# A change to a kernel

A Trainium2 kernel in raw Bass. Each change is traced through the code before it is run; then its result is given, and at the end why.

## The inputs

From the reference program:

~~~python
kernel_name = 'mk_vit_tower_postln_d1_tok_img768_r4_eac02f'
~~~

The reference program's inputs, by name, type and shape:

~~~text
x: float32 [16, 96, 96, 3]
L0_tok_W: float32 [768, 192]
L0_tok_b: float32 [192]
L0_attn_w_qkv: float32 [2304, 192]
L0_attn_w_out: float32 [192, 768]
L0_attn_b_out: float32 [192]
L0_attn_scale: float32 [12]
L0_ffn_Wr: float32 [192, 8]
L0_ffn_br: float32 [8]
L0_ffn_Wgu: float32 [8, 192, 384]
L0_ffn_bgu: float32 [8, 384]
L0_ffn_Wd: float32 [8, 192, 192]
L0_ffn_bd: float32 [8, 192]
~~~

## The kernel

This version passes the check below. Parts that the changes do not touch are left out, as marked.

~~~python
import math
import concourse.bass as bass
from concourse import mybir
from contextlib import ExitStack
D = 192
DA, DB = 128, 64
PD, NC = 768, 6
B, SEQ = 16, 36
T = B * SEQ
TH = T // 2
H, DH = 12, 64
NP = H // 2
E, FI = 8, 192
NPAIR = E // 2
NT = 3 * NPAIR
IMG = 3
GRP = IMG * SEQ
SIZES = [GRP] * (B // IMG) + [SEQ * (B % IMG)] * (B % IMG > 0)
OFFS = [GRP * g for g in range(len(SIZES))]
NG = len(SIZES)
NU = 2 * NG
BANK = 512
HB = 3
# ... lines 24 to 27 left out
C_TOKB, C_BOUT, C_SCALE, C_BR, C_BGU, C_IOTA, C_WR, C_BD = 0, 2, 4, 10, 18, 42, 50, 66
C_SMALL = C_BD + D
TD = 96
# ... lines 31 to 35 left out
def vit_layer(nc, xw_in, w_qkv_a, w_qkv_b, w_out, w_gu_a, w_gu_b, w_down, small, out):
# ... lines 37 to 41 left out
    with ctx:
        def sb(name, shape, dt=f32):
            return ctx.enter_context(nc.sbuf_tensor(name, shape, dt))
        def sem(name):
            return ctx.enter_context(nc.semaphore(name))
        def f(ap):
            return ap.bitcast(f32)
# ... lines 49 to 55 left out
        h1T = reg_r[:, 8064:8064 + 3 * T].rearrange("p (k n) -> p k n", k=3)
# ... lines 57 to 59 left out
        V = reg_x[:, 0:NG * PD].rearrange("p (g n) -> p g n", g=NG)
# ... lines 61 to 74 left out
        sm = sb("sm", [128, C_SMALL])
# ... lines 76 to 82 left out
        h1 = sb("h1", [128, 2, D])
        w2T = sb("w2T", [128, T], f32r)
# ... lines 85 to 89 left out
        ident = sb("ident", [128, 128])
# ... lines 91 to 111 left out
        var_e = sb("var_e", [128, 1])
        rstd = sb("rstd", [128, 1])
        lg = sb("lg", [128, 8])
# ... lines 115 to 121 stand in the diff
            return ps[:, bank:bank + 2, 0:TH]
        def two(ap):
            return ap.rearrange("p (a n) -> p a n", a=2)
        s_x = [sem(f"s_x{i}") for i in range(NC)]
        s_piece = [sem(f"s_piece{i}") for i in range(17)]
        (s_small, s_wo, s_out) = [sem(n) for n in ("s_small", "s_wo", "s_out")]
        (s_filler, s_fill, s_sel, s_const, s_smprep, s_smhi, s_xhi, s_xlo, s_whi, s_wlod, s_wlop, s_tok, s_hthi, s_htlo, s_hb,
# ... lines 129 to 135 stand in the diff
                "s_filler s_fill s_sel s_const s_smprep s_smhi s_xhi s_xlo s_whi s_wlod s_wlop s_tok s_hthi s_htlo s_hb "
# ... lines 137 to 143 stand in the diff
        for s in range(3):
            pieces.append([(w_qkv_a[s], 0, 128)])
            pieces.append([(w_qkv_b[s], 0, 64), (w_qkv_b[s], 64, 128)])
# ... lines 147 to 169 left out
        uses += [("v", g) for g in range(2, NG)]
        slot = {use: 2 * (n % 4) for n, use in enumerate(uses)}
# ... lines 172 to 174 left out
                return None
            kind, j = uses[n - 4]
            return {"qk": s_raw, "sum": s_root, "v": s_vev}[kind], j + 1
# ... lines 178 to 184 stand in the diff
        Z0_AT = NT + 4
        def e_bank(n):
            return 3 * (place(n) % 2)
# ... lines 188 to 191 left out
        def _(sp):
            for c in range(NC):
                sp.dma_start(xs[:, c], xw_in[c]).then_inc(s_x[c], 16)
                if c == 0:
                    sp.dma_start(sm[:, :], small).then_inc(s_small, 16)
# ... lines 197 to 208 left out
        def _(pool):
            nc.gpsimd.memset(filler[:, :], 0.0).then_inc(s_filler, 1)
            for t, value in ((ident[:, :], 0.0), (fold[:, :], 0.0), (onehot_f, 0.0), (mask_lf, 0.0),
                             (half[:, :], -0.5), (euler[:, :], math.e), (w2[:, :], 0.0), (mask_rf, MASKED)):
                nc.gpsimd.memset(t, value).then_inc(s_fill, 1)
            pool.wait_ge(s_fill, 8)
            def fill(ap, base, pattern, value, n):
                pool.wait_ge(s_sel, n)
                nc.gpsimd.affine_select(out=ap, in_=ap, compare_op=ALU.not_equal, fill=value, base=base,
                                        pattern=pattern, channel_multiplier=1).then_inc(s_sel, 1)
            nc.gpsimd.affine_select(out=ident[:, :], in_=ident[:, :], compare_op=ALU.not_equal, fill=1.0, base=0,
                                    pattern=[[-1, 128]], channel_multiplier=1).then_inc(s_sel, 1)
            fold3 = fold[:, :].rearrange("p (a n) -> p a n", a=2)
            fill(fold3, 0, [[0, 2], [-1, 64]], 1.0, 1)
            fill(fold3, -64, [[0, 2], [-1, 64]], 1.0, 2)
# ... lines 224 to 231 stand in the diff
                raw = raw_piece(k)
                if k in P_WD:
                    c = 4 * P_WD.index(k)
                    raw = raw.rearrange("p (c n) -> p c n", c=4)
                    nc.gpsimd.tensor_tensor(wd[:, c:c + 4, 256:384], raw[:, :, 0:DA], f(wd[:, c:c + 4, 0:DA]),
                                            ALU.subtract).then_inc(s_wlop, 1)
                    nc.gpsimd.tensor_tensor(wd[:, c:c + 4, 192:256], raw[:, :, DA:D], f(wd[:, c:c + 4, 128:192]),
                                            ALU.subtract).then_inc(s_wlop, 1)
                else:
                    dst = piece_dst(k)
                    if k >= 8:
                        pool.wait_ge(s_v, NG)
                    nc.gpsimd.tensor_tensor(dst[:, 1, :], raw, f(dst[:, 0, :]), ALU.subtract).then_inc(s_wlop, 1)
            def add_square(m):
# ... lines 246 to 248 left out
                nc.gpsimd.tensor_tensor(ss[:, 1], ss[:, 1], sq[:, m % 3], ALU.add).then_inc(s_ssk, 1)
# ... lines 250 to 253 left out
            def k_norm(g):
# ... lines 255 to 259 left out
                nc.gpsimd.tensor_tensor(kk, kk, rnorm[:, 1:2, o:o + n].to_broadcast([128, NP, n]),
                                        ALU.mult).then_inc(s_kn, 1)
            def probs(u):
                n = SIZES[u // 2]
                pool.wait_ge(s_rinv, u + 1)
                pp = Pr[0:n, u % 2, 0:6 * n].rearrange("p (h j) -> p h j", h=6)
                nc.gpsimd.tensor_tensor(pp, pp, rinv[0:n, u % 2, :].unsqueeze(2).to_broadcast([n, 6, n]),
                                        ALU.mult).then_inc(s_p, 1)
            def root(g, n, ve, done):
                pool.wait_ge(ve, g + 1)
                nc.gpsimd.tensor_tensor(rstd[0:n, :], var_e[0:n, :], half[0:n, :], ALU.pow).then_inc(done, 1)
            def gap_exp(g):
                n = SIZES[g]
                pool.wait_ge(s_gap, g + 1)
                nc.gpsimd.tensor_tensor(rt[0:n, 3:4], euler[0:n, :], rt[0:n, 2:3], ALU.pow).then_inc(s_egap, 1)
            def z_root(a):
                pool.wait_ge(s_zve, a + 1)
                nc.gpsimd.tensor_tensor(zrstd[0:TD, a, :], zvar[0:TD, a, :], half[0:TD, :].to_broadcast([TD, 3]),
                                        ALU.pow).then_inc(s_zrstd, 1)
            def act_lo(n):
                pool.wait_ge(s_ahi, n + 1)
                nc.gpsimd.tensor_tensor(acts[:, n % NACT, 1], act_f[:, n % 4], f(acts[:, n % NACT, 0]),
                                        ALU.subtract).then_inc(s_alo, 1)
            w_lo(6)
# ... lines 284 to 307 stand in the diff
                act_lo(n)
                if n == NT + 8:
                    z_root(0)
            z_root(1)
        @block.scalar
        def _(act):
            def x_hi(c):
                act.wait_ge(s_x[c], 16)
                nc.scalar.activation(xw[:, c, 0, :], xs[:, c, :], ACT.Copy).then_inc(s_xhi, 1)
            def w_hi(k):
# ... lines 318 to 323 left out
                else:
                    dst = piece_dst(k)[:, 0, :]
                    if k >= 8:
                        act.wait_ge(s_v, NG)
                nc.scalar.activation(dst, raw, ACT.Copy).then_inc(s_whi, 1)
            act.wait_ge(s_small, 16)
            nc.scalar.activation(small_hi[:, :], sm[:, C_WR:C_SMALL], ACT.Copy).then_inc(s_smhi, 1)
# ... lines 331 to 334 left out
            for t in range(2):
                act.wait_ge(s_tok, t + 1)
                nc.scalar.activation(two(hT[:, t]), halves(4 + 2 * t), ACT.Identity,
                                     bias=sm[:, C_TOKB + t:C_TOKB + t + 1]).then_inc(s_hthi, 1)
            def h_bias(t):
                act.wait_ge(s_htlo, t + 1)
                act.wait_ge(s_smprep, 4)
                nc.scalar.activation(two(hb[:, t]), halves(4 + 2 * t), ACT.Identity,
                                     bias=tbo[:, t:t + 1]).then_inc(s_hb, 1)
# ... lines 344 to 353 left out
            def root(t):
                act.wait_ge(s_fold, t + 1)
                nc.scalar.activation(two(rnorm[:, t]), halves(slot["sum", t]), ACT.Sqrt).then_inc(s_root, 1)
# ... lines 357 to 389 left out
            def exps(u):
                n = SIZES[u // 2]
                act.wait_ge(s_sub, u + 1)
                if u >= 2:
                    act.wait_ge(s_pt, u - 1)
                b = s_bank(u)
                nc.scalar.activation(Pr[0:n, u % 2, 0:6 * n].rearrange("p (b n) -> p b n", b=2),
                                     ps[0:n, b:b + 2, 0:HB * n], ACT.Exp).then_inc(s_e, 1)
            def pt_evac(u):
# ... lines 399 to 402 left out
                nc.scalar.activation(PT[0:n, u % 2, 0:6 * n].rearrange("p (b n) -> p b n", b=2),
                                     ps[0:n, 4:6, 0:HB * n], ACT.Copy).then_inc(s_ptev, 1)
            def o_evac(u):
                g, j = divmod(u, 2)
                n = SIZES[g]
# ... lines 408 to 410 left out
                nc.scalar.activation(oT[:, g % 2, 3 * j:3 * j + 3, 0:n],
                                     ps[:, O_BANK, 0:HB * n].rearrange("p (m n) -> p m n", m=3), ACT.Copy)\
                    .then_inc(s_oev, 1)
            def h1_evac(g):
# ... lines 415 to 425 stand in the diff
                cg = C_BGU + 6 * (c // 3) + c % 3
                act.wait_ge(s_gm, n + 1)
                if n >= 4:
                    act.wait_ge(s_act, n - 3)
                nc.scalar.activation(glu[:, n % 4], ps[:, e_bank(n), 0:TH], ACT.Gelu_apprx_sigmoid,
                                     bias=sm[:, cg:cg + 1]).then_inc(s_glu, 1)
            def act_hi(n):
                act.wait_ge(s_act, n + 1)
                if n >= NACT:
                    act.wait_ge(s_dn, n - NACT + 1)
                nc.scalar.activation(acts[:, n % NACT, 0], act_f[:, n % 4], ACT.Copy).then_inc(s_ahi, 1)
            def z_scale(i):
                act.wait_ge(s_zrstd, 1)
                act.wait_ge(s_znb, 1)
                nc.scalar.activation(res[0:TD, i, :], zs[0:TD, i, :], ACT.Identity, bias=znb[0:TD, i:i + 1],
                                     scale=zrstd[0:TD, 0, i:i + 1]).then_inc(s_res, 1)
            def z_copy(a):
# ... lines 443 to 445 left out
                nc.scalar.activation(zT[:, 0], ps[:, ACC, 0:TH], ACT.Copy).then_inc(s_z, 1)
            def z_evac():
                act.wait_ge(s_zt, 1)
                nc.scalar.activation(zs[0:TD, 0:2, :], ps[0:TD, z_bank(0), 0:2 * D].rearrange("p (i n) -> p i n", i=2),
# ... lines 450 to 464 stand in the diff
                if k >= 6:
# ... lines 466 to 490 stand in the diff
                if n == NT + 3:
                    z_copy(0)
                if n == NT + 4:
# ... lines 494 to 497 left out
            act_hi(2 * NT - 1)
            z_copy(1)
        @block.vector
        def _(dve):
            def x_lo(c):
                dve.wait_ge(s_x[c], 16)
                dve.wait_ge(s_xhi, c)
                nc.vector.tensor_tensor(xw[:, c, 1, :], xs[:, c, :], f(xw[:, c, 0, :]), ALU.subtract).then_inc(s_xlo, 1)
            def w_lo(k):
# ... lines 507 to 509 left out
                nc.vector.tensor_tensor(dst[:, 1, :], raw_piece(k), f(dst[:, 0, :]), ALU.subtract).then_inc(s_wlod, 1)
            nc.vector.memset(small_eps[:, :], NORM_EPS)
            dve.wait_ge(s_small, 16)
            nc.vector.reciprocal(inv_scale[:, :], sm[:, C_SCALE:C_SCALE + NP]).then_inc(s_smprep, 1)
            nc.vector.tensor_scalar_add(bup1[:, :], sm[:, C_BGU:C_BGU + 2 * NT].rearrange(
                "p (s u k) -> p s u k", s=NPAIR, u=2)[:, :, 1], 1.0).then_inc(s_smprep, 1)
            nc.vector.tensor_tensor(tbo[:, :], sm[:, C_TOKB:C_TOKB + 2], sm[:, C_BOUT:C_BOUT + 2],
                                    ALU.add).then_inc(s_smprep, 1)
            dve.wait_ge(s_smhi, 1)
            nc.vector.tensor_tensor(small_lo[:, :], sm[:, C_WR:C_SMALL], f(small_hi[:, :]),
                                    ALU.subtract).then_inc(s_smprep, 1)
# ... lines 521 to 524 left out
            up = slice(64, 128)
            dve.wait_ge(s_hthi, 1)
            nc.vector.scalar_tensor_tensor(out=two(hT[:, 2]), in0=halves(4), scalar=sm[:, C_TOKB:C_TOKB + 1],
                                           in1=two(f(hT[:, 0])), op0=ALU.add, op1=ALU.subtract).then_inc(s_htlo, 1)
            dve.wait_ge(s_hthi, 2)
# ... lines 530 to 536 stand in the diff
            nc.vector.tensor_copy(mask_l[:, :], mask_lf)
            nc.vector.tensor_copy(mask_r[:, :], mask_rf).then_inc(s_const, 1)
            def raw(m):
                dve.wait_ge(s_sq, m + 1)
                if m < NP:
                    nc.vector.tensor_scalar(two(qk[:, m]), halves(slot["qk", m]), inv_scale[:, m:m + 1], None,
                                            ALU.mult).then_inc(s_raw, 1)
                else:
                    nc.vector.tensor_copy(two(qk[:, m]), halves(slot["qk", m])).then_inc(s_raw, 1)
            def add_square(m):
                if m > 1:
                    dve.wait_ge(s_ssq, m - 1)
                nc.vector.tensor_tensor(ss[:, 0], ss[:, 0], sq[:, m % 3], ALU.add).then_inc(s_ssq, 1)
            def first_norm(t):
                dve.wait_ge(s_root, t + 1)
                nc.vector.tensor_scalar_add(rnorm[:, t, 0:GRP], rnorm[:, t, 0:GRP], NORM_EPS).then_inc(s_eps0, 1)
                dve.wait_ge(s_eps0, t + 1)
                nc.vector.reciprocal(rnorm[:, t, 0:GRP], rnorm[:, t, 0:GRP]).then_inc(s_rec0, 1)
            def q_norm(g):
                n, o = SIZES[g], OFFS[g]
                qq = qk[:, 0:NP, o:o + n]
                if g == 0:
                    dve.wait_ge(s_r0, 1)
                    dve.wait_ge(s_raw, NP)
                elif g == 1:
                    dve.wait_ge(s_r, 1)
                nc.vector.tensor_tensor(qq, qq, rnorm[:, 0:1, o:o + n].to_broadcast([128, NP, n]),
                                        ALU.mult).then_inc(s_qn, 1)
# ... lines 565 to 601 left out
            def sum_recip(u):
                n = SIZES[u // 2]
                dve.wait_ge(s_e, u + 1)
                nc.vector.reduce_sum(psum_e[0:n, u % 2, :], Pr[0:n, u % 2, 0:6 * n].rearrange("p (h j) -> p h j", h=6),
                                     X).then_inc(s_sum, 1)
                dve.wait_ge(s_sum, u + 1)
                if u >= 2:
                    dve.wait_ge(s_p, u - 1)
                nc.vector.reciprocal(rinv[0:n, u % 2, :], psum_e[0:n, u % 2, :]).then_inc(s_rinv, 1)
# ... lines 611 to 617 left out
            def ln1_stats(g):
                n = SIZES[g]
# ... lines 620 to 622 left out
                statistics(g, ps[0:n, L_BANK, 0:D], s_st, s_mv, s_ve)
            def ln1(g):
                n = SIZES[g]
                dve.wait_ge(s_rstd, g + 1)
                if g >= 2:
                    dve.wait_ge(s_ht, g - 1)
                nc.vector.tensor_scalar(h1[0:n, g % 2, 0:D], ps[0:n, L_BANK, 0:D], mv[0:n, 0:1], rstd[0:n, 0:1],
                                        ALU.subtract, ALU.mult).then_inc(s_h1, 1)
# ... lines 631 to 677 stand in the diff
                dve.wait_ge(s_um, n + 1)
                if n >= 4:
                    dve.wait_ge(s_act, n - 3)
                nc.vector.tensor_scalar(upw[:, n % 4], ps[:, b + 1, 0:TH], bup1[:, c:c + 1], LIMIT + 1,
                                        ALU.add, ALU.min).then_inc(s_u, 1)
                if n >= 1:
                    expert_act(n - 1)
                dve.wait_ge(s_bm, n + 1)
                dve.wait_ge(s_u, n + 1)
                nc.vector.scalar_tensor_tensor(out=upw[:, n % 4], in0=upw[:, n % 4], scalar=1.0 - LIMIT,
                                               in1=ps[:, b + 2, 0:TH], op0=ALU.max, op1=ALU.mult).then_inc(s_b, 1)
            def expert_act(n):
# ... lines 690 to 693 left out
                nc.vector.scalar_tensor_tensor(out=act_f[:, n % 4], in0=glu[:, n % 4], scalar=GLU_LIMIT,
                                               in1=upw[:, n % 4], op0=ALU.min, op1=ALU.mult).then_inc(s_act, 1)
            def act_lo(n):
                dve.wait_ge(s_ahi, n + 1)
                nc.vector.tensor_tensor(acts[:, n % NACT, 1], act_f[:, n % 4], f(acts[:, n % NACT, 0]),
                                        ALU.subtract).then_inc(s_alod, 1)
# ... lines 700 to 719 left out
            def ln2_scale(a):
                dve.wait_ge(s_zrstd, a + 1)
                dve.wait_ge(s_res, 3)
                for i in range(3):
# ... lines 724 to 763 stand in the diff
            router_top(5)
            expert_in(5)
            router_weights(5)
            expert_in(6)
            for n in range(7, 2 * NT):
                expert_in(n)
                if n == 7:
                    w2_lo(5)
# ... lines 772 to 777 left out
                if n == NT + 10:
                    dve.wait_ge(s_zrstd, 1)
                    nc.vector.scalar_tensor_tensor(out=znb[0:TD, :], in0=zmv[0:TD, 0, :, 0], scalar=-1.0,
                                                   in1=zrstd[0:TD, 0, :], op0=ALU.mult, op1=ALU.mult).then_inc(s_znb, 1)
# ... lines 782 to 790 left out
        def _(pe):
# ... lines 792 to 802 left out
            for c in range(1, NC):
                hi, lo = xw[:, c, 0], xw[:, c, 1]
                pe.wait_ge(s_xhi, c)
                for t in range(2):
                    for wx, px in ((hi, hi), (hi, lo), (lo, hi)):
                        if t == 0 and wx is hi and px is lo:
                            pe.wait_ge(s_xlo, c)
                        for a in range(2):
                            last = mm(ps[:, 4 + 2 * t + a, 0:TH], wx[:, T + 128 * t:T + 128 * t + 128],
                                      px[:, TH * a:TH * a + TH], start=False,
                                      stop=(c == NC - 1 and wx is lo))
                    if c == NC - 1:
                        last.then_inc(s_tok, 1)
            def wide(bank, w_a, w_b, x, a):
                cols = slice(TH * a, TH * a + TH)
                out_ap = ps[:, bank, 0:TH]
# ... lines 819 to 823 left out
            def first_qk():
# ... lines 825 to 837 left out
                for k in range(2):
                    for a in range(2):
                        last = mm(ps[:, a, 0:TH], wb[:, k, 0:128], hT[:, 1, TH * a:TH * a + TH], start=False,
                                  stop=(k == 1))
                last.then_inc(s_qk, 1)
            def qk_unit(m):
# ... lines 844 to 850 left out
                    pe.wait_ge(*slot_read(("qk", m)))
                for a in range(2):
                    last = wide(slot["qk", m] + a, lambda k: wqkv[:, s, 0, k, cols],
# ... lines 854 to 860 stand in the diff
                    last = mm(ps[:, slot["sum", t] + a, 0:TH], fold[:, :], ss[:, t, TH * a:TH * a + TH],
                              start=True, stop=True)
                last.then_inc(s_fold, 1)
            def v_proj(g):
                n, o = SIZES[g], OFFS[g]
# ... lines 866 to 869 left out
                for a in range(2):
                    cols = slice(PD // 2 * a, PD // 2 * (a + 1))
                    out_ap = ps[0:n, slot["v", g] + a, 0:PD // 2]
                    mm(out_ap, hT[:, 0, tok], wqkv[:, 2, 0, 0, cols], start=True, stop=False)
# ... lines 874 to 876 left out
                    last = mm(out_ap, hT[:, 1, tok], wqkv[:, 2, 1, 1, cols], start=False, stop=True)
                last.then_inc(s_v, 1)
# ... lines 879 to 890 left out
            def scores(u):
# ... lines 892 to 909 left out
                for m in range(3):
                    for i in range(2):
                        r = slice(64 * i, 64 * i + 64)
                        last = mm(ps[0:n, b + i, m * n:(m + 1) * n], qk[r, 3 * j + m, o:o + n],
                                  qk[r, NP + 3 * j + m, o:o + n], start=False, stop=False, skip_group_check=True)
                last.then_inc(s_s, 1)
            def subtract_max(u):
                n = SIZES[u // 2]
                b = s_bank(u)
                pe.wait_ge(s_mx, u + 1)
                for i in range(2):
                    last = mm(ps[0:n, b + i, 0:HB * n], minus_r[0:n, 0:n],
                              mx_r[0:n, u % 2, HB * i:HB * i + HB].unsqueeze(2).to_broadcast([n, HB, n]),
                              start=False, stop=True, skip_group_check=True)
                last.then_inc(s_sub, 1)
            def p_transpose(u):
                n = SIZES[u // 2]
                if u == 0:
                    pe.wait_ge(s_vev, NG - 1)
# ... lines 929 to 931 left out
                for i in range(2):
                    for m in range(3):
                        last = nc.tensor.transpose(ps[0:n, 4 + i, m * n:(m + 1) * n],
                                                   Pr[0:n, u % 2, (3 * i + m) * n:(3 * i + m + 1) * n], ident[0:n, 0:n])
                last.then_inc(s_pt, 1)
            def weighted(u):
                g, j = divmod(u, 2)
                n = SIZES[g]
                pe.wait_ge(s_ptev, u + 1)
                if u == 0:
# ... lines 942 to 949 stand in the diff
                        last = mm(ps[64 * i:64 * i + 64, O_BANK, m * n:(m + 1) * n], V[0:n, g, c:c + 64],
                                  PT[0:n, u % 2, (3 * i + m) * n:(3 * i + m + 1) * n], start=True, stop=True)
                last.then_inc(s_pv, 1)
            def project(g):
                n, o = SIZES[g], OFFS[g]
                pe.wait_ge(s_oev, 2 * g + 2)
                if g == 0:
                    pe.wait_ge(s_wo, 16)
# ... lines 958 to 965 stand in the diff
                       skip_group_check=True)
                mm(ps[0:n, L_BANK, 0:DA], hb[:, 0, tok], ident[:, :], start=False, stop=False, skip_group_check=True)
                mm(ps[0:n, L_BANK, DA:D], hb[:, 1, tok], ident[:, 0:DB], start=False, stop=True,
# ... lines 969 to 985 stand in the diff
                mm(out_ap, h1T[:, 2, tok], a_hi, start=False, stop=False, skip_group_check=True)
                mm(out_ap, h1T[:, 1, tok], b_hi, start=False, stop=False, skip_group_check=True)
# ... lines 988 to 995 stand in the diff
                s, k = divmod(c, 3)
                cols = slice(TH * a, TH * a + TH)
                b = e_bank(n)
                if n == 0:
                    pe.wait_ge(s_e, NU)
                    pe.wait_ge(s_h1lo, 6)
                    pe.wait_ge(s_w2lo, 3)
                if n == 1:
                    pe.wait_ge(s_ptev, NU)
                if n == NT:
                    pe.wait_ge(s_h1lo, 2 * NG)
                if a == 0 and k == 0:
                    pe.wait_ge(*lo_done(P_GU[s][1]))
                back = [q for q in range(2 * NT) if place(q) == place(n) - 2]
                if place(n) - 2 == Z0_AT:
                    pe.wait_ge(s_zs, 2)
                for u in range(2):
                    if back:
                        pe.wait_ge((s_glu, s_u)[u], back[0] + 1)
                    part = slice(384 * u + 128 * k, 384 * u + 128 * k + 128)
                    last = wide(b + u, lambda j: wgu[:, gu_place(s), 0, j, part],
                                lambda j: wgu[:, gu_place(s), 1, j, part], h1T, a)
                    last.then_inc((s_gm, s_um)[u], 1)
                if back:
                    pe.wait_ge(s_b, back[0] + 1)
                if n == NT:
                    pe.wait_ge(s_w2lo, NG)
                first = 256 * s + (0, 128, 64)[k]
                mm(ps[:, b + 2, 0:TH], onehot[:, first:first + 128], w2T[:, cols], start=True, stop=True)\
                    .then_inc(s_bm, 1)
            def residual(a):
                if a == 0:
                    pe.wait_ge(s_oev, NU)
                    pe.wait_ge(s_w2lo, NG)
                    pe.wait_ge(s_lg, NG)
# ... lines 1031 to 1054 left out
            def z_tiles(a):
# ... lines 1056 to 1064 left out
                for i in range(3):
                    o = D * (i % 2)
                    tok = slice(TD * i, TD * i + TD)
                    nc.tensor.transpose(ps[0:TD, b + i // 2, o:o + DA], zT[:, 0, tok], ident[:, :])
                    last = mm(ps[0:TD, b + i // 2, o + DA:o + D], zT[:, 1, tok], fold[:, 0:DB], start=True, stop=True)
                last.then_inc(s_zt, 1)
# ... lines 1071 to 1107 stand in the diff
            expert(6)
            expert(7)
            w_transpose(5)
            expert(8)
            residual(0)
            for n in range(9, 2 * NT):
                expert(n)
# ... lines 1115 to 1125 left out
def kernel(x, L0_tok_W, L0_tok_b, L0_attn_w_qkv, L0_attn_w_out, L0_attn_b_out, L0_attn_scale, L0_ffn_Wr, L0_ffn_br,
# ... lines 1127 to 1130 left out
    def arr(a):
        return np.asarray(a)
# ... lines 1133 to 1144 left out
    w_gu = tiles(arr(L0_ffn_Wgu).transpose(1, 0, 2).reshape(D, E * 2 * FI)).transpose(1, 0, 2)
    b_gu = tiles(arr(L0_ffn_bgu).reshape(1, E * 2 * FI)).reshape(NPAIR * 6, 128).T
    wd = arr(L0_ffn_Wd).reshape(NPAIR, 2, FI, D)
    wd = np.concatenate([wd[:, :, :DA].reshape(NPAIR, 2 * DA, D), wd[:, :, DA:].reshape(NPAIR, 2 * DB, D)], axis=1)
    wd = wd.reshape(3, 4, 128, D).transpose(0, 2, 1, 3).reshape(3, 128, 4 * D)
    small = np.zeros((128, C_SMALL), np.float32)
    for col, vec in ((C_TOKB, arr(L0_tok_b)), (C_BOUT, arr(L0_attn_b_out))):
        small[:, col] = vec[:DA]
        small[:DB, col + 1] = small[DB:, col + 1] = vec[DA:]
    small[:, C_SCALE:C_SCALE + NP] = np.repeat(arr(L0_attn_scale).reshape(NP, 2).T, DH, axis=0)
    small[:, C_BR:C_BR + E] = arr(L0_ffn_br)
    small[:, C_BGU:C_BGU + 2 * NT] = b_gu
# ... lines 1157 to 1163 stand in the diff
    arrays, aps = {}, []
    for name, a in ins.items():
        arrays[name] = np.ascontiguousarray(a)
        aps.append(nc.dram_tensor(name, a.shape, mybir.dt.float32, kind="ExternalInput").ap())
    out = nc.dram_tensor("out", (T, D), mybir.dt.float32, kind="ExternalOutput").ap()
    vit_layer(nc, *aps, out)
    r = run_bass_kernel_spmd(nc, [arrays], core_ids=[0])
    return r.results[0]["out"].reshape(B, SEQ, D)
~~~

## The check

Each version is built for the chip and then run in the instruction-level simulator with its race detector on. The run must end, and the outputs must be finite and agree with the reference within bounds. A version can fail by a data race, a semaphore race, a deadlock, NaN or inf, wrong values, a read of memory that it has not written, or a refusal by the build. The simulator fills memory that was never written with NaN and refuses most reads of bytes that still belong to an earlier tile.

## Change 1, to the kernel above

~~~diff
--- before.py
+++ after.py
@@ -115,7 +115,8 @@
         top = sb("top", [128, 8])
         top_i = sb("top_i", [128, 8], u32)
         rt = sb("rt", [128, 8])
-        sel = sb("sel", [128, 2, 8])
+        far = sb("far", [128, 2, 8])
+        p2 = sb("p2", [128, 2])
         w2 = sb("w2", [128, 128])
         ps = ctx.enter_context(nc.psum_tensor("ps", [128, 8, BANK], f32))
         def halves(bank):
@@ -129,7 +130,7 @@
          s_qk, s_sq, s_raw, s_ssq, s_ssk, s_fold, s_root, s_eps0, s_rec0, s_r0, s_nln, s_r, s_v, s_vev, s_qn, s_kn0, s_kn,
          s_s, s_mx, s_sub, s_e, s_sum, s_rinv, s_p, s_pt, s_ptev, s_pv, s_oev, s_op,
          s_st, s_mv, s_ve, s_rstd, s_h1, s_ht, s_h1hi, s_h1lo, s_lgm, s_lg, s_top, s_gap, s_ti, s_idx, s_egap,
-         s_rs, s_p1, s_sel0, s_sel1, s_w2, s_wt, s_w2hi, s_w2lo,
+         s_rs, s_p1, s_far, s_p2, s_w2, s_wt, s_w2hi, s_w2lo,
          s_gm, s_um, s_bm, s_glu, s_u, s_b, s_act, s_ahi, s_alo, s_alod, s_dn, s_z, s_zd, s_zt, s_zs,
          s_zst, s_zmv, s_zve, s_zrstd, s_znb, s_res) = [
             sem(n) for n in (
@@ -137,7 +138,7 @@
                 "s_qk s_sq s_raw s_ssq s_ssk s_fold s_root s_eps0 s_rec0 s_r0 s_nln s_r s_v s_vev s_qn s_kn0 s_kn "
                 "s_s s_mx s_sub s_e s_sum s_rinv s_p s_pt s_ptev s_pv s_oev s_op "
                 "s_st s_mv s_ve s_rstd s_h1 s_ht s_h1hi s_h1lo s_lgm s_lg s_top s_gap s_ti s_idx s_egap "
-                "s_rs s_p1 s_sel0 s_sel1 s_w2 s_wt s_w2hi s_w2lo "
+                "s_rs s_p1 s_far s_p2 s_w2 s_wt s_w2hi s_w2lo "
                 "s_gm s_um s_bm s_glu s_u s_b s_act s_ahi s_alo s_alod s_dn s_z s_zd s_zt s_zs "
                 "s_zst s_zmv s_zve s_zrstd s_znb s_res").split()]
         pieces = []
@@ -178,7 +179,7 @@
         def s_bank(u):
             return 2 * (u % 2)
         O_BANK, W_COL = 6, HB * GRP
-        L_BANK, HT_COL, LG_COL = 7, D, D + 2 * GRP
+        L_BANK, HT_COL, LG_COL = 7, 0, W_COL + GRP
         ACC = 6
         def place(n):
             return n if n < Z0_AT else n + 1
@@ -224,8 +225,8 @@
             fill(mask_lf.rearrange("p (a n) -> p a n", a=IMG), 0, [[-1, IMG], [0, SEQ]], 1.0, 3)
             fill(mask_rf.rearrange("p (h a n) -> p h a n", h=HB, a=IMG), 0, [[0, HB], [-1, IMG], [0, SEQ]], 0.0, 4)
             onehot3 = onehot_f.rearrange("p (e n) -> p e n", e=E)
-            fill(onehot3, 0, [[-1, E], [0, 128]], 1.0, 5)
-            fill(onehot3, -32, [[-1, E], [0, 128]], 1.0, 6)
+            for i, row in enumerate((0, E, 32, 32 + E)):
+                fill(onehot3, -row, [[-1, E], [0, 128]], 1.0, 5 + i)
             def w_lo(k):
                 pool.wait_ge(*arrival(k))
                 pool.wait_ge(s_whi, k + 1)
@@ -284,24 +285,24 @@
             w_lo(7)
             k_norm(1)
             for k in range(0, NU):
-                if k >= 4 and k % 2 == 0 and k // 2 - 2 < NG:
+                if k >= 4 and k % 2 == 0:
                     root(k // 2 - 2, SIZES[k // 2 - 2], s_ve, s_rstd)
-                if k >= 5 and k % 2 == 1 and k // 2 - 2 < NG:
-                    gap_exp(k // 2 - 2)
-                if k < NU:
-                    probs(k)
-                if k % 2 == 0 and 2 + k // 2 < NG:
+                probs(k)
+                if k in (0, 2, 4, 6):
                     k_norm(2 + k // 2)
+                if k >= 6 and k % 2 == 0:
+                    gap_exp(k // 2 - 3)
                 if k in (1, 3, 5):
                     w_lo(8 + k // 2)
-                if 7 <= k < NU:
+                if k >= 7:
                     w_lo(k + 4)
             w_lo(16)
             root(4, SIZES[4], s_ve, s_rstd)
+            gap_exp(3)
+            act_lo(0)
+            act_lo(1)
+            root(5, SIZES[5], s_ve, s_rstd)
             gap_exp(4)
-            act_lo(0)
-            root(5, SIZES[5], s_ve, s_rstd)
-            act_lo(1)
             act_lo(2)
             gap_exp(5)
             for n in range(3, LAST_LO):
@@ -415,11 +416,31 @@
                 n, o = SIZES[g], OFFS[g]
                 act.wait_ge(s_ht, g + 1)
                 nc.scalar.activation(h1T[:, 0:2, o:o + n],
-                                     ps[:, L_BANK, HT_COL:HT_COL + 2 * n].rearrange("p (k n) -> p k n", k=2),
+                                     ps[:, O_BANK, HT_COL:HT_COL + 2 * n].rearrange("p (k n) -> p k n", k=2),
                                      ACT.Copy).then_inc(s_h1hi, 1)
+            def choose(g):
+                n = SIZES[g]
+                iota = sm[0:n, C_IOTA:C_IOTA + 8]
+                act.wait_ge(s_idx, g + 1)
+                if g >= 1:
+                    act.wait_ge(s_w2, 2 * g)
+                for j in range(2):
+                    nc.scalar.activation(far[0:n, j, :], iota, ACT.Abs, bias=rt[0:n, j:j + 1], scale=-1.0)\
+                        .then_inc(s_far, 1)
+                act.wait_ge(s_p1, g + 1)
+                nc.scalar.activation(p2[0:n, :], rt[0:n, 4:6], ACT.Copy, scale=rt[0:n, 3:4]).then_inc(s_p2, 1)
+                act.wait_ge(s_far, 2 * g + 2)
+                act.wait_ge(s_p2, g + 1)
+                if g >= 1:
+                    act.wait_ge(s_wt, g)
+                for j, prob in enumerate((rt[0:n, 4:6], p2[0:n, :])):
+                    nc.scalar.activation(w2[0:n, 0:64].rearrange("p (a e) -> p a e", a=2)[:, :, 8 * j:8 * j + 8],
+                                         far[0:n, j:j + 1, :].to_broadcast([n, 2, 8]), ACT.Relu,
+                                         bias=prob[:, 0:1], scale=prob[:, 1:2]).then_inc(s_w2, 1)
             def w2_hi(g):
                 n, o = SIZES[g], OFFS[g]
                 act.wait_ge(s_wt, g + 1)
+                act.wait_ge(s_ht, min(g + 2, NG))
                 nc.scalar.activation(w2T[:, o:o + n], ps[:, O_BANK, W_COL:W_COL + n], ACT.Copy).then_inc(s_w2hi, 1)
             def expert(n):
                 c = n % NT
@@ -450,15 +471,16 @@
                                      ACT.Copy).then_inc(s_zs, 1)
                 nc.scalar.activation(zs[0:TD, 2, :], ps[0:TD, z_bank(0) + 1, 0:D], ACT.Copy).then_inc(s_zs, 1)
             for k in range(0, NU):
-                if k < NU:
-                    exps(k)
-                if 2 <= k < NU + 2:
+                exps(k)
+                if k >= 7 and k % 2 == 1:
+                    choose(k // 2 - 3)
+                if k >= 2:
                     o_evac(k - 2)
-                if 1 <= k < NU + 1:
+                if k >= 1:
                     pt_evac(k - 1)
-                if k >= 4 and k % 2 == 0 and k // 2 - 2 < NG:
+                if k >= 5 and k % 2 == 1:
                     h1_evac(k // 2 - 2)
-                if k >= 6 and k % 2 == 0 and k // 2 - 3 < NG:
+                if k >= 7 and k % 2 == 1:
                     w2_hi(k // 2 - 3)
                 if k in (0, 2, 4):
                     w_hi(8 + k // 2)
@@ -466,25 +488,28 @@
                     w_hi(k + 5)
             o_evac(10)
             pt_evac(11)
-            h1_evac(4)
-            w2_hi(3)
             expert(0)
+            choose(3)
             o_evac(11)
             expert(1)
             act_hi(0)
+            h1_evac(4)
+            w2_hi(3)
             expert(2)
             act_hi(1)
             expert(3)
+            act_hi(2)
+            choose(4)
             h1_evac(5)
             w2_hi(4)
-            act_hi(2)
             expert(4)
             act_hi(3)
             expert(5)
             act_hi(4)
+            choose(5)
             expert(6)
+            act_hi(5)
             w2_hi(5)
-            act_hi(5)
             for n in range(7, 2 * NT):
                 expert(n)
                 act_hi(n - 1)
@@ -530,7 +555,7 @@
             nc.vector.scalar_tensor_tensor(out=two(hT[up, 1]), in0=ps[up, 6:8, 0:TH],
                                            scalar=sm[up, C_TOKB + 1:C_TOKB + 2], in1=two(f(hT[up, 1])),
                                            op0=ALU.add, op1=ALU.subtract).then_inc(s_htlo, 1)
-            dve.wait_ge(s_sel, 7)
+            dve.wait_ge(s_sel, 9)
             nc.vector.tensor_scalar(minus_r[:, :], ident[:, :], -1.0, None, ALU.mult)
             nc.vector.tensor_copy(ident_r[:, :], ident[:, :])
             nc.vector.tensor_copy(onehot[:, :], onehot_f)
@@ -631,47 +656,37 @@
             def h1_lo(g):
                 n, o = SIZES[g], OFFS[g]
                 dve.wait_ge(s_h1hi, g + 1)
-                nc.vector.tensor_tensor(h1T[:, 2, o:o + n], ps[:, L_BANK, HT_COL:HT_COL + n], f(h1T[:, 0, o:o + n]),
+                nc.vector.tensor_tensor(h1T[:, 2, o:o + n], ps[:, O_BANK, HT_COL:HT_COL + n], f(h1T[:, 0, o:o + n]),
                                         ALU.subtract).then_inc(s_h1lo, 1)
-                nc.vector.tensor_tensor(h1T[up, 1, o:o + n], ps[up, L_BANK, HT_COL + n:HT_COL + 2 * n],
+                nc.vector.tensor_tensor(h1T[up, 1, o:o + n], ps[up, O_BANK, HT_COL + n:HT_COL + 2 * n],
                                         f(h1T[up, 1, o:o + n]), ALU.subtract).then_inc(s_h1lo, 1)
             def router_top(g):
                 n = SIZES[g]
                 dve.wait_ge(s_lgm, g + 1)
-                nc.vector.tensor_tensor(lg[0:n, :], ps[0:n, L_BANK, LG_COL:LG_COL + 8], sm[0:n, C_BR:C_BR + 8],
+                if g >= 1:
+                    dve.wait_ge(s_w2, 2 * g)
+                nc.vector.tensor_tensor(lg[0:n, :], ps[0:n, O_BANK, LG_COL:LG_COL + 8], sm[0:n, C_BR:C_BR + 8],
                                         ALU.add).then_inc(s_lg, 1)
                 dve.wait_ge(s_lg, g + 1)
                 nc.vector.max(top[0:n, :], lg[0:n, :]).then_inc(s_top, 1)
                 dve.wait_ge(s_top, g + 1)
-                nc.vector.tensor_tensor(rt[0:n, 2:3], top[0:n, 1:2], top[0:n, 0:1], ALU.subtract).then_inc(s_gap, 1)
+                nc.vector.tensor_scalar(rt[0:n, 2:3], top[0:n, 1:2], top[0:n, 0:1], None, ALU.subtract)\
+                    .then_inc(s_gap, 1)
                 nc.vector.max_index(top_i[0:n, :], top[0:n, :], lg[0:n, :]).then_inc(s_ti, 1)
                 dve.wait_ge(s_ti, g + 1)
                 nc.vector.tensor_copy(rt[0:n, 0:2], top_i[0:n, 0:2]).then_inc(s_idx, 1)
             def router_weights(g):
                 n = SIZES[g]
-                iota = sm[0:n, C_IOTA:C_IOTA + 8]
                 dve.wait_ge(s_egap, g + 1)
-                nc.vector.tensor_scalar_add(rt[0:n, 6:7], rt[0:n, 3:4], 1.0).then_inc(s_rs, 1)
-                dve.wait_ge(s_idx, g + 1)
-                nc.vector.tensor_scalar(sel[0:n, 0], iota, rt[0:n, 1:2], rt[0:n, 3:4], ALU.is_equal,
-                                        ALU.mult).then_inc(s_sel0, 1)
-                dve.wait_ge(s_rs, g + 1)
-                nc.vector.reciprocal(rt[0:n, 4:5], rt[0:n, 6:7]).then_inc(s_p1, 1)
-                dve.wait_ge(s_sel0, g + 1)
-                nc.vector.scalar_tensor_tensor(out=sel[0:n, 1], in0=iota, scalar=rt[0:n, 0:1], in1=sel[0:n, 0],
-                                               op0=ALU.is_equal, op1=ALU.add).then_inc(s_sel1, 1)
-                dve.wait_ge(s_sel1, g + 1)
-                dve.wait_ge(s_p1, g + 1)
-                if g >= 1:
-                    dve.wait_ge(s_wt, g)
-                nc.vector.tensor_scalar(w2[0:n, 0:64].rearrange("p (a e) -> p a e", a=2)[:, :, 0:8],
-                                        sel[0:n, 1:2, :].to_broadcast([n, 2, 8]), rt[0:n, 4:5], None,
-                                        ALU.mult).then_inc(s_w2, 1)
+                nc.vector.tensor_scalar(rt[0:n, 6:7], rt[0:n, 3:4], 1.0, None, ALU.add).then_inc(s_rs, 1)
+                nc.vector.tensor_scalar(rt[0:n, 7:8], rt[0:n, 3:4], -1.0, -1.0, ALU.mult, ALU.add).then_inc(s_rs, 1)
+                dve.wait_ge(s_rs, 2 * g + 2)
+                nc.vector.reciprocal(rt[0:n, 4:6], rt[0:n, 6:8]).then_inc(s_p1, 1)
             def w2_lo(g):
                 n, o = SIZES[g], OFFS[g]
                 dve.wait_ge(s_w2hi, g + 1)
-                nc.vector.tensor_tensor(w2T[32:40, o:o + n], ps[32:40, O_BANK, W_COL:W_COL + n],
-                                        f(w2T[32:40, o:o + n]), ALU.subtract).then_inc(s_w2lo, 1)
+                nc.vector.tensor_tensor(w2T[32:48, o:o + n], ps[32:48, O_BANK, W_COL:W_COL + n],
+                                        f(w2T[32:48, o:o + n]), ALU.subtract).then_inc(s_w2lo, 1)
             def expert_in(n):
                 c = n % NT
                 b = e_bank(n)
@@ -724,40 +739,41 @@
                     nc.vector.tensor_scalar(res[0:TD, 3 * a + i, :], z_tile(a, i), zmv[0:TD, a, i, 0:1],
                                             zrstd[0:TD, a, i:i + 1], ALU.subtract, ALU.mult).then_inc(s_res, 1)
             row_max(0)
+            q_norm(1)
             for k in range(0, NU):
-                if k >= 4 and k % 2 == 0 and k // 2 - 2 < NG:
+                if k >= 4 and k % 2 == 0:
                     ln1_stats(k // 2 - 2)
-                if k >= 7 and k % 2 == 1 and k // 2 - 3 < NG:
-                    w2_lo(k // 2 - 3)
+                if k >= 7 and k % 2 == 1:
+                    router_weights(k // 2 - 3)
                 if k + 1 < NU:
                     row_max(k + 1)
-                if k >= 5 and k % 2 == 1 and k // 2 - 2 < NG:
-                    router_top(k // 2 - 2)
-                if k >= 4 and k % 2 == 0 and k // 2 - 2 < NG:
+                if k >= 4 and k % 2 == 0:
                     ln1(k // 2 - 2)
-                if k < NU:
-                    sum_recip(k)
+                if k in (1, 3, 5, 7):
+                    q_norm(k // 2 + 2)
+                sum_recip(k)
                 if k == 0:
-                    q_norm(1)
                     v_evac(5)
-                if k >= 4 and k % 2 == 0 and k // 2 - 2 < NG:
+                if k >= 6 and k % 2 == 0:
+                    router_top(k // 2 - 3)
+                if k >= 5 and k % 2 == 1:
                     h1_lo(k // 2 - 2)
-                if k >= 5 and k % 2 == 1 and k // 2 - 2 < NG:
-                    router_weights(k // 2 - 2)
-                if k % 2 == 0 and 2 + k // 2 < NG:
-                    q_norm(2 + k // 2)
+                if k >= 7 and k % 2 == 1:
+                    w2_lo(k // 2 - 3)
             ln1_stats(4)
+            router_top(3)
             ln1(4)
             expert_in(0)
+            router_weights(3)
+            expert_in(1)
             h1_lo(4)
             w2_lo(3)
-            expert_in(1)
+            expert_in(2)
             router_top(4)
-            expert_in(2)
             ln1_stats(5)
-            router_weights(4)
             ln1(5)
             expert_in(3)
+            router_weights(4)
             h1_lo(5)
             w2_lo(4)
             expert_in(4)
@@ -854,7 +870,7 @@
                                 lambda k: wqkv[:, s, 1, k, cols], hT, a)
                 last.then_inc(s_qk, 1)
             def norm_sum(t):
-                pe.wait_ge(s_sel, 7)
+                pe.wait_ge(s_sel, 9)
                 pe.wait_ge(s_ssk if t else s_ssq, 5)
                 pe.wait_ge(*slot_read(("sum", t)))
                 for a in range(2):
@@ -942,8 +958,12 @@
                     pe.wait_ge(s_vev, NG)
                 else:
                     pe.wait_ge(s_oev, u)
+                if u >= 4 and u % 2 == 0:
+                    pe.wait_ge(s_h1lo, u - 2)
+                if u >= 6 and u % 2 == 0:
+                    pe.wait_ge(s_w2lo, u // 2 - 2)
                 if u >= 5 and u % 2 == 1:
-                    pe.wait_ge(s_w2lo, (u - 3) // 2)
+                    pe.wait_ge(s_lg, (u - 3) // 2)
                 for m in range(3):
                     for i in range(2):
                         c = 128 * (3 * j + m) + 64 * i
@@ -958,8 +978,6 @@
                     pe.wait_ge(s_hb, 2)
                 else:
                     pe.wait_ge(s_h1, g)
-                    pe.wait_ge(s_h1lo, 2 * g)
-                    pe.wait_ge(s_lg, g)
                 tok = slice(o, o + n)
                 for m in range(NP):
                     mm(ps[0:n, L_BANK, 0:D], oT[:, g % 2, m, 0:n], wout[:, m, :], start=(m == 0), stop=False,
@@ -969,17 +987,21 @@
                    skip_group_check=True).then_inc(s_op, 1)
             def h1_transpose(g):
                 n = SIZES[g]
+                pe.wait_ge(s_oev, min(2 * g + 4, NU))
                 pe.wait_ge(s_h1, g + 1)
-                nc.tensor.transpose(ps[:, L_BANK, HT_COL:HT_COL + n], h1[0:n, g % 2, 0:DA], ident[0:n, 0:n])
+                nc.tensor.transpose(ps[:, O_BANK, HT_COL:HT_COL + n], h1[0:n, g % 2, 0:DA], ident[0:n, 0:n])
                 for i in range(2):
-                    last = mm(ps[64 * i:64 * i + 64, L_BANK, HT_COL + n:HT_COL + 2 * n], h1[0:n, g % 2, DA:D],
+                    last = mm(ps[64 * i:64 * i + 64, O_BANK, HT_COL + n:HT_COL + 2 * n], h1[0:n, g % 2, DA:D],
                               ident[0:n, 0:n], start=True, stop=True, skip_group_check=True)
                 last.then_inc(s_ht, 1)
             def logits(g):
                 n, o = SIZES[g], OFFS[g]
                 tok = slice(o, o + n)
                 pe.wait_ge(s_h1lo, 2 * (g + 1))
-                out_ap = ps[0:n, L_BANK, LG_COL:LG_COL + 8]
+                pe.wait_ge(s_oev, min(2 * g + 5, NU))
+                if g >= 1:
+                    pe.wait_ge(s_w2lo, g - 1)
+                out_ap = ps[0:n, O_BANK, LG_COL:LG_COL + 8]
                 a_hi, a_lo, b_hi, b_lo = small_hi[:, 0:8], small_lo[:, 0:8], small_hi[:, 8:16], small_lo[:, 8:16]
                 mm(out_ap, h1T[:, 0, tok], a_hi, start=True, stop=False, skip_group_check=True)
                 mm(out_ap, h1T[:, 0, tok], a_lo, start=False, stop=False, skip_group_check=True)
@@ -988,8 +1010,9 @@
                 mm(out_ap, h1T[:, 1, tok], b_lo, start=False, stop=True, skip_group_check=True).then_inc(s_lgm, 1)
             def w_transpose(g):
                 n = SIZES[g]
-                pe.wait_ge(s_w2, g + 1)
-                pe.wait_ge(s_oev, min(2 * g + 5, NU))
+                pe.wait_ge(s_w2, 2 * g + 2)
+                pe.wait_ge(s_oev, min(2 * g + 6, NU))
+                pe.wait_ge(s_lg, min(g + 1, NG))
                 nc.tensor.transpose(ps[:, O_BANK, W_COL:W_COL + n], w2[0:n, :], ident[0:n, 0:n]).then_inc(s_wt, 1)
             def expert(n):
                 a, c = divmod(n, NT)
@@ -1071,37 +1094,37 @@
             scores(0)
             v_proj(4)
             for k in range(0, NU):
-                if k < NU:
-                    subtract_max(k)
+                subtract_max(k)
                 if k + 1 < NU:
                     scores(k + 1)
-                if k >= 5 and k % 2 == 1:
-                    logits(k // 2 - 2)
                 if k == 0:
                     v_proj(5)
-                if 2 <= k < NU + 2:
+                if k >= 2:
                     weighted(k - 2)
-                if 1 <= k < NU + 1:
+                if k >= 1:
                     p_transpose(k - 1)
-                if k >= 4 and k % 2 == 0 and k // 2 - 2 < NG:
+                if k >= 6 and k % 2 == 0:
+                    logits(k // 2 - 3)
+                if k >= 7 and k % 2 == 1:
+                    w_transpose(k // 2 - 3)
+                if k >= 5 and k % 2 == 1:
                     h1_transpose(k // 2 - 2)
-                if k >= 6 and k % 2 == 0 and k // 2 - 3 < NG:
-                    w_transpose(k // 2 - 3)
-                if k >= 3 and k % 2 == 1 and k // 2 - 1 < NG:
+                if k >= 3 and k % 2 == 1:
                     project(k // 2 - 1)
-            expert(0)
             weighted(10)
             p_transpose(11)
+            logits(3)
+            expert(0)
+            weighted(11)
+            expert(1)
+            w_transpose(3)
             h1_transpose(4)
-            w_transpose(3)
-            expert(1)
-            weighted(11)
+            project(5)
+            expert(2)
             logits(4)
-            expert(2)
-            project(5)
             expert(3)
+            w_transpose(4)
             h1_transpose(5)
-            w_transpose(4)
             expert(4)
             logits(5)
             expert(5)
@@ -1157,7 +1180,8 @@
     small[:, C_IOTA:C_IOTA + E] = np.arange(E)
     small[:, C_WR:C_WR + E] = arr(L0_ffn_Wr)[:DA]
     small[:DB, C_WR + E:C_WR + 2 * E] = small[DB:, C_WR + E:C_WR + 2 * E] = arr(L0_ffn_Wr)[DA:]
-    small[0:E, C_BD:C_BD + D] = small[32:32 + E, C_BD:C_BD + D] = arr(L0_ffn_bd)
+    for row in (0, E, 32, 32 + E):
+        small[row:row + E, C_BD:C_BD + D] = arr(L0_ffn_bd)
     ins = {"xw_in": xw, "w_qkv_a": wqkvT[:, :DA], "w_qkv_b": wqkvT[:, DA:], "w_out": w_outT,
            "w_gu_a": w_gu[:, :DA], "w_gu_b": w_gu[:, DA:], "w_down": wd, "small": small}
     nc = bacc.Bacc("TRN2", target_bir_lowering=False, num_devices=1)
~~~

### Trace

1. Hunks in order.
- `sel` goes; `far` [128,2,8] and `p2` [128,2] arrive (net 8 bytes per partition).
- `s_sel0`, `s_sel1` become `s_far`, `s_p2` in both lists.
- `HT_COL` = 0 and `LG_COL` = 324+108 = 432; both regions move to O_BANK (6). L_BANK (7) keeps only `project`.
- `onehot` gets four rows of fills.
- Pool: `gap_exp` and `root` are reordered.
- ACT: `h1_evac` reads bank 6; `choose` is new; `w2_hi` gains `act.wait_ge(s_ht, min(g + 2, NG))`; order changes.
- `s_sel` waits become 9. DVE: `h1_lo`, `router_top` read bank 6; `router_weights` is shortened; `w2_lo` covers 32:48; order changes.
- PE: waits of `weighted`, `project`, `h1_transpose`, `logits`, `w_transpose` change; order changes.
- Host: bias rows for 0, 8, 32, 40.

2. Counts. `s_sel`: ident 1, fold 3, masks 5, four onehot fills with n = 5..8, so 9. The waits for 9 match. Column ranges in bank 6: O 0:324, W 324:432, LG 432:440; HT takes at most 216 columns. All fit in 512.

3. Values of `choose`. `rt[6:8]` holds 1+e and -e-1; `reciprocal` gives p and -p in `rt[4:6]`. `Abs(-iota + idx)` is the distance; `Relu(p - p*far)` gives p at distance 0 and 0 elsewhere. `p2` is that pair times e. Columns 0:16 and 32:48 are filled, and both onehot and bias rows match, so the two experts' weights add. The values hold. ACTIVATE takes per-partition scale and bias, so the operands are of the documented form.

4. Reuse of `rt`, `far`, `w2`. `router_top(g)` waits `s_w2` >= 2g, so `choose(g-1)` is finished before `rt` changes. `gap_exp(g)` follows `s_gap`, after that wait. `choose(g)` waits `s_wt` >= g before writing `w2`. Ordered.

5. Progress, k = 6 and 7. PE k=6: `weighted(4)` waits `s_h1lo` >= 2 (DVE k=5), then `logits(0)` needs `s_oev` >= 5, from ACT `o_evac(4)` at k=6. DVE `router_top(0)` ends k=6; Pool `gap_exp(0)`, DVE `router_weights(0)` at k=7 and ACT `choose(0)` follow. PE k=7: `w_transpose(0)`, then `h1_transpose(1)` with `s_h1` >= 2 from DVE k=6, and `w2_hi(0)` needs `s_ht` >= 2, which that gives. No cycle.

6. Progress, tail. `choose(3)` needs `router_weights(3)`, after `expert_in(0)`, after PE `expert(0)`. `h1_transpose(5)` needs `ln1(5)`, which needs Pool `root(5)` behind `act_lo(1)`; that needs `act_hi(1)`, which needs `expert_act(1)` inside `expert_in(2)`, ahead of `ln1(5)` on DVE. `w_transpose(4)` needs `choose(4)`, from `router_weights(4)` after `expert_in(3)`, and PE has issued `expert(3)` already. No deadlock in the printed part.

7. Bank 6 is now touched by PE, ACT and DVE for four regions. Is each PE write ordered with every reader? `weighted(6)` waits `s_h1lo` >= 4 and `s_w2lo` >= 1, so readers of HT(1) and W(0) are done. `logits(1)` waits `s_oev` >= 7. `weighted(7)` waits `s_lg` >= 2. `w_transpose(1)` waits `s_oev` >= 8. `h1_transpose(2)` follows, with `w2_hi(1)` held until `s_ht` >= 3, so ACT does not read while it writes. In the loop the PE side closes.

8. After `weighted(11)` the tail has no `weighted` to carry those waits. PE order: `w_transpose(3)`, `h1_transpose(4)`, `project(5)`, `expert(2)`, `logits(4)`. `logits(4)` waits `s_h1lo` >= 10, `s_oev` >= 12 and
`pe.wait_ge(s_w2lo, g - 1)`, that is 3. The fourth increment comes from `w2_lo(3)`. On DVE, `h1_lo(4)` raises `s_h1lo` to 10 and `w2_lo(3)` is issued after it. On ACT, `h1_evac(4)` is followed by `w2_hi(3)`.
Does another wait cover it? `expert(2)` has back = [0], so it waits `s_glu`, `s_u` and `s_b` >= 1; `expert(0)` asked for `s_w2lo` 3; `project(5)` adds `s_h1` >= 5. None reaches `s_w2hi` 4 or `s_w2lo` 4. So `logits(4)` writes bank 6, columns 432:440, partitions 0:108, while `w2_lo(3)` may read `ps[32:48, O_BANK, 324:432]` and `w2_hi(3)` may read 128 partitions. The bytes differ, but bank and quadrant are the same, and the Trainium skill's PSUM page says such accesses collide whatever the columns.

9. `logits(5)` repeats it: it waits `s_w2lo` >= 4, while `w2_lo(4)` gives the fifth; `expert(4)` between waits only for `s_glu`, `s_u`, `s_b` 3. By contrast `w_transpose(4)` waits `s_lg` >= 5, from `router_top(4)`, issued on DVE behind `w2_lo(3)`.

10. ACT against DVE on bank 6. At k=7 ACT runs `h1_evac(1)`, then `w2_hi(0)`; DVE `h1_lo(1)` waits only `s_h1hi` >= 2, and reads `ps[:, O_BANK, 0:n]`. `w2_hi(0)` waits `s_wt` 1 and `s_ht` 2, both already met by the time `h1_evac(1)` ran. When `h1_evac(1)` completes, both engines are free to read bank 6 in all quadrants with nothing between them. Before the change `h1_lo` read bank 7 and `w2_hi` bank 6. The skill's PSUM page counts ScalarE read against VectorE read on one bank × quadrant as a collision. The kernel orders such pairs elsewhere: `h_bias` waits `s_htlo`, though it uses nothing `hT` lo produces, and `raw` waits `s_sq`. This pair lacks the like, for every g from 0 to 4.

11. Other places. `project` lost its `s_h1lo` and `s_lg` waits, but bank 7 no longer holds those regions, and `s_h1` >= g closes `ln1`'s reads. `residual(0)` waits `s_w2lo` and `s_lg` at NG before bank 6 is reused. `expert(0)` still waits `s_w2lo` 3.

12. Weighing. Values and progress hold. Two unordered uses of bank 6 remain: `h1_lo(g+1)` beside `w2_hi(g)`, met first at k=7 and released by the same event, and `logits(4)` and `logits(5)` beside `w2_hi`/`w2_lo` because the count is one short. The bytes are disjoint, so it rests on the bank rule. The forecast is a PSUM bank conflict reported as a data race.

Verdict before the run: it fails with a data race (chance of passing: 22 in 100).

### Result

The version failed with a data race.

~~~text
PsumBankConflict: PSUM bank conflict (core 0): DVE READ(ps) and the earlier Activation READ(ps) both use PSUM bank 6, partitions 0-31, and nothing orders them: the earlier instruction is Activation instruction #72 and engine DVE is only synchronized with Activation instructions through #71.
Prior Instruction I-496 : ACT Activation wait:S[s_ht]>=2 out=[dt.float32r@w2T_set:[[576, 128], [1, 108]]] in=[dt.float32@ps_set+3396:[[4096, 128], [1, 108]], 0, 1, 0] func=ActivationFunctionType.Copy  update:S[s_w2hi]++1
Current Instruction I-987 : DVE TensorTensor wait:S[s_h1hi]>=2 out=[dt.float32r@reg_r_set+9324:[[9984, 128], [1, 108]]] in=[dt.float32@ps_set+3072:[[4096, 128], [1, 108]], dt.float32@reg_r_set+8172:[[9984, 128], [1, 108]]] op=AluOpType.subtract  update:S[s_h1lo]++1
~~~

## Trying a fix

Step 10 found this: I-496 is `w2_hi(0)`, I-987 is `h1_lo(1)`, both reading bank 6. `h1_lo(g)` needs `s_w2hi` >= g, leaving PE's order alone. The separate shortfall of steps 8 and 9 is mended too: `logits(g)` needs `s_w2lo` >= g.

~~~diff
--- before.py
+++ after.py
@@ -657,4 +657,6 @@
                 n, o = SIZES[g], OFFS[g]
                 dve.wait_ge(s_h1hi, g + 1)
+                if g >= 1:
+                    dve.wait_ge(s_w2hi, g)
                 nc.vector.tensor_tensor(h1T[:, 2, o:o + n], ps[:, O_BANK, HT_COL:HT_COL + n], f(h1T[:, 0, o:o + n]),
                                         ALU.subtract).then_inc(s_h1lo, 1)
@@ -1001,5 +1003,5 @@
                 pe.wait_ge(s_oev, min(2 * g + 5, NU))
                 if g >= 1:
-                    pe.wait_ge(s_w2lo, g - 1)
+                    pe.wait_ge(s_w2lo, g)
                 out_ap = ps[0:n, O_BANK, LG_COL:LG_COL + 8]
                 a_hi, a_lo, b_hi, b_lo = small_hi[:, 0:8], small_lo[:, 0:8], small_hi[:, 8:16], small_lo[:, 8:16]
~~~

`h1_lo(g)` now starts after `w2_hi(g - 1)`, which ACT issues right behind `h1_evac(g)`; its `s_wt` and `s_ht` counts are already met, so no cycle arises. `logits(4)` and `logits(5)` now wait for `w2_lo(3)` and `w2_lo(4)`, each ahead of anything on DVE that needs those logits. Earlier groups already had these counts through `weighted`. The main risk is a hidden fault in left-out lines or in values. Chance of passing: 84 in 100.

The patched version passed the check.

The run confirms both added waits together; neither was tested alone, and the patched version was not run on a chip. By the code the patch cures the named collision and the shortfall at `logits(4)` and `logits(5)`. It gives up only the overlap of `h1_lo(g)` with `w2_hi(g - 1)`, which is the collision itself, and that of `logits(4)` and `logits(5)` with `w2_hi`/`w2_lo`, the shortfall of steps 8 and 9. The same pair could be ordered the other way on ACT, with `w2_hi(g)` waiting for `s_h1lo` >= 2 * min(g + 2, NG); that form was not run.

## Why change 1 failed

The deciding rule is in the Trainium skill's PSUM page: two engines on one bank × quadrant collide, reads against reads included, whatever the columns. Before the change separate banks protected the same lines: `h1_lo` read `L_BANK` and `w2_hi` read `O_BANK`. By that page an overlap on a chip raises `PSUM_COLLISION` and mostly gives wrong read data, so a chip run could give wrong output; the failing version was not run on a chip.

The trace in hindsight. The forecast of a failure by a bank conflict was right, and step 10 decided it. Recounted: `s_sel` reaches 9; `weighted(6)` waits `s_h1lo` 4 and `s_w2lo` 1; `logits(4)` waits `s_w2lo` 3 where `w2_lo(3)` gives the fourth. The second fault, of steps 8 and 9, was in the failing version by the code, though no message names it; in the patched version `logits(g)` waits `s_w2lo` for g. That version leaves `choose` and the issue orders as they were, so its pass settles the values of step 3 and the progress of steps 5 and 6 for the check. Steps 5 and 6 lean partly on waits in left-out lines, such as those of `o_evac` and `expert_act`; steps 8 to 10 rest on printed lines for the two faults.

To carry over. When a PSUM region moves into a bank that another engine also reads or writes, list every pair of accesses by different engines that share a 32-partition quadrant of that bank, reads with reads too, and find the wait or chain of waits that orders each, even where the columns are disjoint. Where one wait used to arrive through a neighbouring instruction, recheck its count in the tail, where that neighbour is absent.
